# A change to a kernel

A Trainium2 kernel in Tile for eight cores. Each change is traced through the code before it is run; then its result is given, and at the end why.

## The inputs

From the reference program:

~~~python
kernel_name = 'mk_flamingo_gated_d1_seqx_r8_43eec0'
~~~

The reference program's inputs, by name, type and shape, before any split over the cores:

~~~text
x: bfloat16 [4, 256, 256]
ctx_1024: bfloat16 [4, 256, 128]
g_xattn: bfloat16 [1]
g_ffn: bfloat16 [1]
L0_xattn_in_proj_w: bfloat16 [256, 128]
L0_xattn_conv_w: bfloat16 [256, 1, 4]
L0_xattn_conv_b: bfloat16 [256]
L0_xattn_x_proj_w: bfloat16 [40, 256]
L0_xattn_dt_proj_w: bfloat16 [256, 8]
L0_xattn_dt_proj_b: bfloat16 [256]
L0_xattn_A_log: bfloat16 [256, 16]
L0_xattn_D: bfloat16 [256]
L0_ffn_gate_w: bfloat16 [32, 256]
L0_ffn_w_gate_proj: bfloat16 [32, 96, 256]
L0_ffn_w_up_proj: bfloat16 [32, 96, 256]
L0_ffn_w_down_proj: bfloat16 [32, 256, 96]
~~~

## The kernel

This version passes the check below.

~~~python
import dataclasses
import numpy as np
import ml_dtypes
import concourse.bass as bass
from concourse import mybir
from concourse.replica_groups import get_cc_xor_peer_info
AF = mybir.ActivationFunctionType
OP = mybir.AluOpType
BF = mybir.dt.bfloat16
F32 = mybir.dt.float32
FR = mybir.dt.float32r
GROUPS = [list(range(8))]
NEG = -3.0e38
def input_shard_spec():
    b = ("core_a", "core_b")
    e = ("core_a", "core_b", "hbm")
    return {
        "x": (b, "hbm", None),
        "ctx_1024": (b, None, None),
        "L0_xattn_dt_proj_w": ("hbm", None),
        "L0_xattn_dt_proj_b": ("hbm",),
        "L0_xattn_A_log": ("hbm", None),
        "L0_xattn_D": ("hbm",),
        "L0_ffn_w_gate_proj": (e, None, None),
        "L0_ffn_w_up_proj": (e, None, None),
        "L0_ffn_w_down_proj": (e, None, None),
    }
def _tup(p):
    return dataclasses.astuple(p) if dataclasses.is_dataclass(p) else tuple(p)
def _sel():
    c = np.zeros((64, 12, 128), np.float32)
    for j in range(24):
        m = j // 4
        for q in range(128):
            c[32 * (m % 2) + (j * 128 + q) // 96, (m // 2) * 4 + j % 4, q] = 1.0
    return c.astype(ml_dtypes.bfloat16)
def kernel(tc, ins, outs):
    nc = tc.nc
    out = outs[0]
    V, S, G, T = nc.vector, nc.scalar, nc.gpsimd, nc.tensor
    ET = mybir.EngineType
    seldram = nc.inline_tensor(_sel(), name="kselect")
    pid = nc.vector.partition_id()
    hid = pid % 2
    with tc.manual_schedule(engines={ET.PE, ET.Activation, ET.DVE, ET.Pool, ET.SP}):
        _body(tc, nc, ins, out, V, S, G, T, seldram, hid)
def _body(tc, nc, ins, out, V, S, G, T, seldram, hid):
    ET = mybir.EngineType
    with tc.sbuf_pool(name="sb", bufs=1) as sb:
        def t(shape, dt, name):
            return sb.tile(shape, dt, name=name)
        idt = t([128, 128], BF, "idt")
        gbt = t([128, 8], BF, "gbt")
        ctx = t([128, 2, 128], BF, "ctx")
        inw = t([128, 2, 128], BF, "inw")
        cw = t([128, 2, 4], BF, "cw")
        cb = t([128, 2], BF, "cb")
        xpw = t([40, 256], BF, "xpw")
        dtw = t([128, 8], BF, "dtw")
        dtb = t([128, 1], BF, "dtb")
        alog = t([128, 16], BF, "alog")
        dd = t([128, 1], BF, "dd")
        gx = t([128, 1], BF, "gx")
        gf = t([128, 1], BF, "gf")
        xt = t([128, 256], BF, "xt")
        gw = t([32, 256], BF, "gw")
        wgn = t([128, 3, 256], BF, "wgn")
        wun = t([128, 3, 256], BF, "wun")
        wdn = t([128, 2, 4, 96], BF, "wdn")
        sel = t([64, 12, 128], BF, "sel")
        V.memset(idt[:], 1.0)
        V.memset(gbt[:], 1.0)
        warm = t([128, 512], BF, "warm")
        V.memset(warm[:], 0.0)
        G.affine_select(out=idt[:], in_=idt[:], pattern=[[-1, 128]], compare_op=OP.is_equal, fill=0.0, base=0, channel_multiplier=1)
        D = nc.sync.dma_start
        D(out=alog[:], in_=ins["L0_xattn_A_log"][:, :])
        D(out=cw[:], in_=ins["L0_xattn_conv_w"][:].rearrange("(a p) o k -> p a (o k)", p=128))
        D(out=inw[:], in_=ins["L0_xattn_in_proj_w"][:].rearrange("(a p) d -> p a d", p=128))
        D(out=ctx[:], in_=ins["ctx_1024"][0].rearrange("(a p) d -> p a d", p=128))
        D(out=xpw[:], in_=ins["L0_xattn_x_proj_w"][:, :])
        D(out=dtw[:], in_=ins["L0_xattn_dt_proj_w"][:, :])
        D(out=cb[:], in_=ins["L0_xattn_conv_b"][:].rearrange("(a p) -> p a", p=128))
        D(out=dtb[:], in_=ins["L0_xattn_dt_proj_b"][:].unsqueeze(1))
        D(out=wgn[:], in_=ins["L0_ffn_w_gate_proj"][:].rearrange("e i h -> (e i) h").rearrange("(c p) h -> p c h", p=128))
        D(out=wun[:], in_=ins["L0_ffn_w_up_proj"][:].rearrange("e i h -> (e i) h").rearrange("(c p) h -> p c h", p=128))
        D(out=dd[:], in_=ins["L0_xattn_D"][:].unsqueeze(1))
        D(out=xt[:], in_=ins["x"][0])
        for hh in range(2):
            D(out=wdn[:, hh], in_=ins["L0_ffn_w_down_proj"][:].rearrange("e (a p) i -> a p e i", p=128)[hh])
        D(out=gx[:], in_=ins["g_xattn"][:].unsqueeze(0).to_broadcast([128, 1]))
        D(out=gf[:], in_=ins["g_ffn"][:].unsqueeze(0).to_broadcast([128, 1]))
        D(out=gw[:], in_=ins["L0_ffn_gate_w"][:, :])
        D(out=sel[:], in_=seldram[:, :, :])
        ident = idt[:]
        gb = gbt[:]
        mhalf = t([128, 1], F32, "mhalf")
        V.memset(mhalf[:], -0.5)
        ctxT = t([128, 260], FR, "ctxT")
        V.memset(ctxT[:, 0:4].bitcast(F32), 0.0)
        dA = [t([128, 2, 256], F32, f"dA{g}") for g in range(8)]
        for g in range(8):
            V.memset(dA[g][:, :, 0:1], 0.0)
        wgu = t([128, 2, 2, 384], BF, "wgu")
        wdt = t([128, 3, 256], BF, "wdt")
        wguA = t([128, 8, 2, 2, 384], BF, "wguA")
        wdA = t([128, 8, 3, 256], BF, "wdA")
        rx = t([128, 2, 128], BF, "rx")
        oall = t([128, 8, 256], BF, "oall")
        szT = t([128, 2, 128], BF, "szT")
        xs = t([128, 2, 256], FR, "xs")
        Brep = t([128, 256], BF, "Brep")
        Crep = t([128, 256], BF, "Crep")
        dsp = t([128, 256], FR, "dsp")
        du = t([128, 256], BF, "du")
        selA = t([128, 128, 16], FR, "selA")
        selI = t([128, 128, 16], BF, "selI")
        diagD = t([128, 128], FR, "diagD")
        xown = t([128, 256], FR, "xown")
        gwT = t([128, 2, 32], BF, "gwT")
        tgx = t([128, 1], F32, "tgx")
        tgf = t([128, 1], F32, "tgf")
        ysend = t([128, 2, 128], BF, "ysend")
        dbu = [None] * 8
        with tc.psum_pool(name="pf", bufs=1, reuse_waits="tile") as pf, tc.collective(
                replica_groups=GROUPS, shared_outs=[wguA[:], rx[:], wdA[:], oall[:]], sems=4) as cc:
            r_gu, r_y, r_wd, r_o = cc.sems
            bk = lambda i, shape, dt: pf.tile(shape, dt, name=f"bk{i}")
            pct = bk(0, [128, 256], BF)
            pwm = bk(1, [128, 512], F32)
            def dummy(n, w=512):
                for _ in range(n):
                    T.matmul(pwm[:, 0:w], lhsT=warm[:, 0:128], rhs=warm[:, 0:w], start=True, stop=True)
            dummy(7)
            apos = t([128, 16], F32, "apos")
            S.activation(apos[:], alog[:], AF.Exp)
            S.preload_act_table(AF.Silu)
            diag = t([128, 2, 4, 128], BF, "diag")
            for a, eng in ((0, V), (1, G)):
                for k in range(4):
                    eng.tensor_scalar(out=diag[:, a, k, :], in0=ident, scalar1=cw[:, a, k:k + 1], scalar2=None, op0=OP.mult)
            def mk_sel(g):
                G.tensor_tensor(out=selA[:, 32 * g:32 * g + 32], in0=ident[:, 32 * g:32 * g + 32].unsqueeze(2).to_broadcast([128, 32, 16]),
                                in1=apos[:].unsqueeze(1).to_broadcast([128, 32, 16]), op=OP.mult)
            mk_sel(0)
            G.tensor_copy(selI[:, 0:64], ident[:, 0:64].unsqueeze(2).to_broadcast([128, 64, 16]))
            mk_sel(1)
            G.tensor_copy(selI[:, 64:128], ident[:, 64:128].unsqueeze(2).to_broadcast([128, 64, 16]))
            mk_sel(2)
            mk_sel(3)
            G.affine_select(out=gbt[:], in_=gbt[:], pattern=[[-16, 8]], compare_op=OP.is_ge, fill=0.0, base=0, channel_multiplier=1)
            G.affine_select(out=gbt[:], in_=gbt[:], pattern=[[16, 8]], compare_op=OP.is_ge, fill=0.0, base=15, channel_multiplier=-1)
            wk = t([128, 2, 4, 128], FR, "wk")
            pw = [bk(2 + a, [128, 4, 128], F32) for a in range(2)]
            T.matmul(pw[0][:], lhsT=inw[:, 0, :], rhs=diag[:, 0], start=True, stop=True)
            for a in range(2):
                T.transpose(pct[:, a * 128:(a + 1) * 128], ctx[:, a, :], ident)
            T.matmul(pw[1][:], lhsT=inw[:, 1, :], rhs=diag[:, 1], start=True, stop=True)
            pm = bk(5, [128, 1024], BF)
            T.transpose(pm[0:8, 128:256], dtw[:], ident)
            for a in range(2):
                T.transpose(pm[:, a * 40:a * 40 + 40], xpw[:, a * 128:(a + 1) * 128], ident[0:40, 0:40])
            S.copy(wk[:, 0, 0:2], pw[0][:, 0:2])
            V.tensor_copy(wk[:, 0, 2:4], pw[0][:, 2:4])
            S.copy(ctxT[:, 3:259], pct[:])
            V.tensor_copy(wk[:, 1, 2:4], pw[1][:, 2:4])
            S.copy(wk[:, 1, 0:2], pw[1][:, 0:2])
            dtwT = t([8, 128], BF, "dtwT")
            V.tensor_copy(dtwT[:], pm[0:8, 128:256])
            px = [bk(4, [128, 256], F32), bk(7, [128, 256], F32)]
            for a in range(2):
                for k in range(4):
                    T.matmul(px[a][:], lhsT=wk[:, a, k, :], rhs=ctxT[:, k:k + 256], start=k == 0, stop=k == 3)
                S.activation(xs[:, a, :], px[a][:], AF.Silu, bias=cb[:, a:a + 1])
                if a == 0:
                    pd = bk(0, [128, 2, 128], F32)
                    for c in range(2):
                        T.matmul(pd[:, c, :], lhsT=xpw[0:8, c * 128:(c + 1) * 128], rhs=dtwT[:], start=True, stop=True)
            S.preload_act_table(AF.Softplus)
            wdp = t([128, 2, 128], FR, "wdp")
            V.tensor_copy(wdp[:], pd[:])
            wbc = t([128, 2, 2, 8, 16], FR, "wbc")
            for a in range(2):
                V.tensor_copy(wbc[:, a], pm[:, a * 40 + 8:a * 40 + 40].rearrange("p (s n) -> p s n", s=2).unsqueeze(2).to_broadcast([128, 2, 8, 16]))
            pdt = bk(6, [128, 256], F32)
            for a in range(2):
                T.matmul(pdt[:], lhsT=wdp[:, a, :], rhs=xs[:, a, :], start=a == 0, stop=a == 1)
            S.activation(dsp[:], pdt[:], AF.Softplus, bias=dtb[:, 0:1])
            S.preload_act_table(AF.Exp)
            pbc = bk(1, [128, 2, 256], F32)
            for s in range(2):
                for a in range(2):
                    T.matmul(pbc[:, s, :], lhsT=wbc[:, a, s].rearrange("p c n -> p (c n)"), rhs=xs[:, a, :], start=a == 0, stop=a == 1)
            pt = [None] * 3
            for i, src in enumerate((wgn, wun)):
                pt[i] = bk(2 + i, [128, 2, 384], BF)
                for hh in range(2):
                    for c in range(3):
                        T.transpose(pt[i][:, hh, c * 128:(c + 1) * 128], src[:, c, hh * 128:(hh + 1) * 128], ident)
            V.tensor_copy(xown[:], xs[:].bitcast(F32)[:, bass.ds(hid, 1), :].rearrange("p a f -> p (a f)"))
            V.tensor_copy(Brep[:], pbc[:, 0, :])
            V.tensor_copy(Crep[:], pbc[:, 1, :])
            V.tensor_tensor(out=du[:], in0=dsp[:].bitcast(F32), in1=xown[:].bitcast(F32), op=OP.mult)
            def mk_pa(g):
                pa = bk((7, 4, 1)[g % 3], [128, 2, 256], F32)
                for q in range(2):
                    k = 2 * g + q
                    T.matmul(pa[:, q, :], lhsT=selA[:, 8 * k:8 * k + 8, :].rearrange("p c n -> p (c n)"), rhs=dsp[:], start=True, stop=True)
                return pa
            def mk_pu(g):
                pu = bk((5, 0)[g % 2], [128, 2, 256], F32)
                for q in range(2):
                    k = 2 * g + q
                    T.matmul(pu[:, q, :], lhsT=selI[:, 8 * k:8 * k + 8, :].rearrange("p c n -> p (c n)"), rhs=du[:], start=True, stop=True)
                return pu
            pas, pus = {}, {}
            pas[0] = mk_pa(0)
            pus[0] = mk_pu(0)
            pus[1] = mk_pu(1)
            pas[1] = mk_pa(1)
            bB = Brep[:].unsqueeze(1).to_broadcast([128, 2, 256])
            bC = Crep[:].unsqueeze(1).to_broadcast([128, 2, 256])
            py = [bk((6, 2)[lh], [128, 128], F32) for lh in range(2)]
            dbu = [t([128, 2, 256], BF, f"dbu{g}") for g in range(8)]
            dub = [t([128, 2, 256], BF, f"dub{g}") for g in range(8)]
            hs = [t([128, 2, 256], BF, f"hs{g}") for g in range(8)]
            hc = [t([128, 2, 256], BF, f"hc{g}") for g in range(8)]
            S.activation(dA[0][:, :, 1:256], pas[0][:, :, 1:256], AF.Exp, scale=-1.0)
            V.tensor_copy(wgu[:, 0], pt[0][:])
            V.tensor_tensor(out=dbu[0][:], in0=pus[0][:], in1=bB, op=OP.mult)
            V.tensor_copy(wgu[:, 1], pt[1][:])
            cc.remote_dma_broadcast_einops(
                wguA[:].rearrange("p r a b c -> p r (a b c)"), wgu[:].rearrange("p a b c -> p (a b c)"), remote_sem=r_gu, repeat="R p f -> S p R f")
            st = t([128, 6], F32, "st")
            mv = t([128, 2], F32, "mv")
            rstd = t([128, 1], F32, "rstd")
            nmr = t([128, 1], F32, "nmr")
            pool_hc = (1, 3, 5)
            def hmul(g):
                (G if g in pool_hc else V).tensor_tensor(out=hc[g][:], in0=hs[g][:], in1=bC, op=OP.mult)
            def ymm(g):
                for lh in range(2):
                    for q in range(2):
                        k = 2 * g + q
                        T.matmul(py[lh][:, 8 * k:8 * k + 8], lhsT=hc[g][:, q, lh * 128:(lh + 1) * 128], rhs=gb, start=False, stop=k == 15, skip_group_check=True)
            for g in range(8):
                if g + 2 < 8:
                    pus[g + 2] = mk_pu(g + 2)
                    pas[g + 2] = mk_pa(g + 2)
                    S.copy(dub[g + 2][:], pus[g + 2][:])
                    G.tensor_tensor(out=dbu[g + 2][:], in0=dub[g + 2][:], in1=bB, op=OP.mult)
                if g + 1 < 8:
                    S.activation(dA[g + 1][:, :, 1:256], pas[g + 1][:, :, 1:256], AF.Exp, scale=-1.0)
                V.tensor_tensor_scan(out=hs[g][:].rearrange("p a b -> p (a b)"), data0=dA[g][:].rearrange("p a b -> p (a b)"),
                                     data1=dbu[g][:].rearrange("p a b -> p (a b)"), initial=0.0, op0=OP.mult, op1=OP.add)
                if g == 0:
                    V.tensor_tensor(out=dbu[1][:], in0=pus[1][:], in1=bB, op=OP.mult)
                    V.tensor_scalar(out=diagD[:], in0=ident, scalar1=dd[:, 0:1], scalar2=None, op0=OP.mult)
                    for lh in range(2):
                        T.matmul(py[lh][:], lhsT=xown[:, lh * 128:(lh + 1) * 128], rhs=diagD[:], start=True, stop=False, skip_group_check=True)
                if g >= 1:
                    hmul(g - 1)
                if g >= 2:
                    ymm(g - 2)
                if g == 1:
                    pwd = bk(3, [128, 3, 256], BF)
                    for hh in range(2):
                        for c in range(3):
                            T.transpose(pwd[:, c, hh * 128:(hh + 1) * 128], wdn[:, hh].rearrange("p e i -> p (e i)")[:, c * 128:(c + 1) * 128], ident)
                    S.copy(wdt[:], pwd[:])
                    V.bn_stats(st[:], xt[:])
                if g == 2:
                    V.bn_aggr(mv[:], st[:])
                if g == 3:
                    V.tensor_scalar(out=rstd[:], in0=mv[:, 1:2], scalar1=1e-5, scalar2=None, op0=OP.add)
                    G.tensor_tensor(out=rstd[:], in0=rstd[:], in1=mhalf[:], op=OP.pow)
                if g == 5:
                    V.tensor_scalar(out=nmr[:], in0=mv[:, 0:1], scalar1=rstd[:, 0:1], scalar2=-1.0, op0=OP.mult, op1=OP.mult)
                if g == 6:
                    szb = t([128, 256], BF, "szb")
                    S.activation(szb[:], xt[:], AF.Silu, bias=nmr[:, 0:1], scale=rstd[:, 0:1])
                    S.activation(tgx[:], gx[:], AF.Tanh)
                    S.activation(tgf[:], gf[:], AF.Tanh)
                    pms = bk(3, [128, 1024], BF)
                    for a in range(2):
                        T.transpose(pms[:, a * 128:(a + 1) * 128], szb[:, a * 128:(a + 1) * 128], ident)
                    for a in range(2):
                        T.transpose(pms[:, 512 + a * 32:544 + a * 32], gw[:, a * 128:(a + 1) * 128], ident[0:32, 0:32])
                    S.activation(szT[:].rearrange("p a c -> p (a c)"), pms[:, 0:256], AF.Copy, scale=tgx[:, 0:1])
                    S.copy(gwT[:].rearrange("p a c -> p (a c)"), pms[:, 512:576])
            hmul(7)
            ymm(6)
            ymm(7)
            pwm = bk(7, [128, 512], F32)
            dummy(9)
            for lh in range(2):
                V.tensor_tensor(out=ysend[:, lh, :], in0=py[lh][:], in1=szT[:, lh, :], op=OP.mult)
            for arm in tc.SwitchCoreId([ET.Pool], n=128):
                lg = arm.logical
                for dst_h in ((lg % 2) ^ 1, lg % 2):
                    p = get_cc_xor_peer_info(lg, dst_h ^ (lg % 2), node_id_4=arm.node_id_4)
                    pid_, rid_, mask_ = _tup(p)
                    cc.remote_dma(rx[:, lg % 2, :], ysend[:, dst_h, :], remote_sem=r_y, pid=pid_, routing_id=rid_, dma_engine_mask=mask_)
            cc.remote_dma_broadcast_einops(wdA[:].rearrange("p r a c -> p r (a c)"), wdt[:].rearrange("p a c -> p (a c)"), remote_sem=r_wd, repeat="R p f -> S p R f")
            cc.wait_inc(r_gu, 16, acquire=[wguA[:]])
            cc.wait_inc(r_y, 32, acquire=[rx[:]])
            x1 = t([128, 256], F32, "x1")
            V.tensor_tensor(out=x1[:], in0=xt[:], in1=rx[:].rearrange("p a c -> p (a c)"), op=OP.add)
            st2 = t([128, 6], F32, "st2")
            mv2 = t([128, 2], F32, "mv2")
            rs2 = t([128, 1], F32, "rs2")
            V.bn_stats(st2[:], x1[:])
            V.bn_aggr(mv2[:], st2[:])
            V.tensor_scalar(out=rs2[:], in0=mv2[:, 1:2], scalar1=1e-5, scalar2=None, op0=OP.add)
            G.tensor_tensor(out=rs2[:], in0=rs2[:], in1=mhalf[:], op=OP.pow)
            xn = t([128, 256], BF, "xn")
            V.tensor_scalar(out=xn[:], in0=x1[:], scalar1=mv2[:, 0:1], scalar2=rs2[:, 0:1], op0=OP.subtract, op1=OP.mult)
            pxn = bk(3, [128, 1024], BF)
            for a in range(2):
                T.transpose(pxn[:, a * 128:(a + 1) * 128], xn[:, a * 128:(a + 1) * 128], ident)
            xnT = t([128, 2, 128], BF, "xnT")
            V.tensor_copy(xnT[:].rearrange("p a c -> p (a c)"), pxn[:, 0:256])
            po = bk(0, [128, 256], F32)
            lg = bk(6, [128, 4, 128], F32)
            for a in range(2):
                T.matmul(lg[:, 0, 0:32], lhsT=xnT[:, a, :], rhs=gwT[:, a, :], start=a == 0, stop=a == 1)
            lgs = lg[:, 0, 0:32]
            mx = t([128, 8], F32, "mx")
            V.max(mx[:], lgs)
            nhm = t([128, 1], F32, "nhm")
            V.tensor_scalar(out=nhm[:], in0=mx[:, 0:1], scalar1=-0.5, scalar2=None, op0=OP.mult)
            lgm = t([128, 32], F32, "lgm")
            V.match_replace(lgm[:], mx[:], lgs, NEG)
            th = t([128, 32], F32, "th")
            S.activation(th[:], lgs, AF.Tanh, bias=nhm[:, 0:1], scale=0.5)
            om = t([128, 32], F32, "om")
            V.tensor_scalar(out=om[:], in0=th[:], scalar1=-1.0, scalar2=1.0, op0=OP.mult, op1=OP.add)
            V.reciprocal(om[:], om[:])
            ex = t([128, 32], F32, "ex")
            V.scalar_tensor_tensor(out=ex[:], in0=th[:], scalar=1.0, in1=om[:], op0=OP.add, op1=OP.mult)
            em = t([128, 32], F32, "em")
            ssum = t([128, 1], F32, "ssum")
            V.scalar_tensor_tensor(out=em[:], in0=lgm[:], scalar=NEG, in1=ex[:], op0=OP.is_equal, op1=OP.mult, accum_out=ssum[:])
            rsum = t([128, 1], F32, "rsum")
            V.reciprocal(rsum[:], ssum[:])
            wts = t([128, 2, 32], BF, "wts")
            V.tensor_scalar(out=wts[:], in0=em[:].unsqueeze(1).to_broadcast([128, 2, 32]), scalar1=rsum[:, 0:1], scalar2=tgf[:, 0:1], op0=OP.mult, op1=OP.mult)
            wtT = t([64, 128], BF, "wtT")
            sgs, t1s, wbs = {}, {}, {}
            def gu(m):
                pg = bk((5, 7)[m % 2], [128, 4, 128], F32)
                pu2 = bk((1, 4)[m % 2], [128, 4, 128], F32)
                for i, pp in enumerate((pg, pu2)):
                    for q in range(4):
                        j = 4 * m + q
                        r, c = j // 3, j % 3
                        for hh in range(2):
                            T.matmul(pp[:, q, :], lhsT=wguA[:, r, i, hh, c * 128:(c + 1) * 128], rhs=xnT[:, hh, :], start=hh == 0, stop=hh == 1)
                sg = sb.tile([128, 4, 128], BF, name="sg", bufs=3)
                S.activation(sg[:], pg[:], AF.Silu)
                t1s[m] = sb.tile([128, 4, 128], BF, name="t1", bufs=6)
                V.tensor_tensor(out=t1s[m][:], in0=pu2[:], in1=sg[:], op=OP.mult)
            def wb(m):
                pwb = [bk((2, 6)[i], [128, 4, 128], F32) for i in range(2)]
                for q in range(4):
                    for i in range(2):
                        T.matmul(pwb[i][:, q, :], lhsT=sel[32 * i:32 * i + 32, 2 * m + q, :], rhs=wtT[32 * i:32 * i + 32, :], start=True, stop=True)
                for i in range(2):
                    wbs[m + i] = sb.tile([128, 4, 128], BF, name="wb", bufs=4)
                    S.copy(wbs[m + i][:], pwb[i][:])
            def down(m):
                hT = sb.tile([128, 4, 128], BF, name="hT", bufs=3)
                (G if m in (1, 2, 3) else V).tensor_tensor(out=hT[:], in0=t1s[m][:], in1=wbs[m][:], op=OP.mult)
                for q in range(4):
                    j = 4 * m + q
                    r, c = j // 3, j % 3
                    T.matmul(po[:], lhsT=hT[:, q, :], rhs=wdA[:, r, c, :], start=j == 0, stop=j == 23)
            cc.wait_inc(r_wd, 16, acquire=[wdA[:]])
            gu(0)
            gu(1)
            gu(2)
            T.transpose(pxn[0:64, 256:384], wts[:].rearrange("p a e -> p (a e)"), ident)
            V.tensor_copy(wtT[:], pxn[0:64, 256:384])
            wb(0)
            gu(3)
            down(0)
            wb(2)
            gu(4)
            down(1)
            gu(5)
            down(2)
            wb(4)
            down(3)
            down(4)
            down(5)
            osend = t([128, 256], BF, "osend")
            V.tensor_tensor(out=osend[:], in0=po[:], in1=x1[:], op=OP.add)
            cc.remote_dma_broadcast_einops(oall[:], osend[:], remote_sem=r_o, repeat="R p f -> S p R f")
            cc.wait_inc(r_o, 16, acquire=[oall[:]])
        for b in range(4):
            eng = nc.sync if b % 2 == 0 else nc.scalar
            eng.dma_start(out=out[b].rearrange("(r p) f -> p r f", p=128), in_=oall[:, 2 * b:2 * b + 2, :])
~~~

## The check

Each version is built for the chip and then run in the instruction-level simulator with its race detector on. The run must end, and the outputs must be finite and agree with the reference within bounds. A version can fail by a data race, a semaphore race, a deadlock, NaN or inf, wrong values, a read of memory that it has not written, or a refusal by the build. The simulator fills memory that was never written with NaN and refuses most reads of bytes that still belong to an earlier tile. Tile gives a tile its slot at its first write; tiles of one tag take their slots in the order in which the code first writes them, while other ready work may be reordered; a deadlock over slots is found when the kernel is built. The race detector takes semaphore waits and drains, with what follows from them, as order. Queue order serves between TensorE's matmuls and transposes, except in the row-tile case below; on another engine it does not order a compute instruction's write after an earlier compute instruction's read, whatever the distance. It also counts as data races, when nothing orders them, two engines on one PSUM bank and 32-partition quadrant, reads included; two matmuls from different row tiles of one tiling mode into one bank and quadrant; and two Pool instructions in which different Q7 cores both read or both write the same 16 partitions, the cores being counted from each operand's start partition. A wait on an engine's compute instruction covers its earlier compute instructions. Most reads of SBUF or PSUM bytes last written under another tensor's name are refused, padding included.

## Change 1, to the kernel above

~~~diff
--- before.py
+++ after.py
@@ -81,11 +81,11 @@
         D(out=xpw[:], in_=ins["L0_xattn_x_proj_w"][:, :])
         D(out=dtw[:], in_=ins["L0_xattn_dt_proj_w"][:, :])
         D(out=cb[:], in_=ins["L0_xattn_conv_b"][:].rearrange("(a p) -> p a", p=128))
+        D(out=xt[:], in_=ins["x"][0])
         D(out=dtb[:], in_=ins["L0_xattn_dt_proj_b"][:].unsqueeze(1))
         D(out=wgn[:], in_=ins["L0_ffn_w_gate_proj"][:].rearrange("e i h -> (e i) h").rearrange("(c p) h -> p c h", p=128))
         D(out=wun[:], in_=ins["L0_ffn_w_up_proj"][:].rearrange("e i h -> (e i) h").rearrange("(c p) h -> p c h", p=128))
         D(out=dd[:], in_=ins["L0_xattn_D"][:].unsqueeze(1))
-        D(out=xt[:], in_=ins["x"][0])
         for hh in range(2):
             D(out=wdn[:, hh], in_=ins["L0_ffn_w_down_proj"][:].rearrange("e (a p) i -> a p e i", p=128)[hh])
         D(out=gx[:], in_=ins["g_xattn"][:].unsqueeze(0).to_broadcast([128, 1]))
@@ -131,43 +131,41 @@
             def dummy(n, w=512):
                 for _ in range(n):
                     T.matmul(pwm[:, 0:w], lhsT=warm[:, 0:128], rhs=warm[:, 0:w], start=True, stop=True)
-            dummy(7)
+            dummy(6)
             apos = t([128, 16], F32, "apos")
             S.activation(apos[:], alog[:], AF.Exp)
             S.preload_act_table(AF.Silu)
             diag = t([128, 2, 4, 128], BF, "diag")
-            for a, eng in ((0, V), (1, G)):
+            for a in range(2):
                 for k in range(4):
-                    eng.tensor_scalar(out=diag[:, a, k, :], in0=ident, scalar1=cw[:, a, k:k + 1], scalar2=None, op0=OP.mult)
-            def mk_sel(g):
+                    V.tensor_scalar(out=diag[:, a, k, :], in0=ident, scalar1=cw[:, a, k:k + 1], scalar2=None, op0=OP.mult)
+            G.tensor_copy(selI[:, 0:64], ident[:, 0:64].unsqueeze(2).to_broadcast([128, 64, 16]))
+            G.tensor_copy(selI[:, 64:128], ident[:, 64:128].unsqueeze(2).to_broadcast([128, 64, 16]))
+            for g in range(4):
                 G.tensor_tensor(out=selA[:, 32 * g:32 * g + 32], in0=ident[:, 32 * g:32 * g + 32].unsqueeze(2).to_broadcast([128, 32, 16]),
                                 in1=apos[:].unsqueeze(1).to_broadcast([128, 32, 16]), op=OP.mult)
-            mk_sel(0)
-            G.tensor_copy(selI[:, 0:64], ident[:, 0:64].unsqueeze(2).to_broadcast([128, 64, 16]))
-            mk_sel(1)
-            G.tensor_copy(selI[:, 64:128], ident[:, 64:128].unsqueeze(2).to_broadcast([128, 64, 16]))
-            mk_sel(2)
-            mk_sel(3)
             G.affine_select(out=gbt[:], in_=gbt[:], pattern=[[-16, 8]], compare_op=OP.is_ge, fill=0.0, base=0, channel_multiplier=1)
             G.affine_select(out=gbt[:], in_=gbt[:], pattern=[[16, 8]], compare_op=OP.is_ge, fill=0.0, base=15, channel_multiplier=-1)
             wk = t([128, 2, 4, 128], FR, "wk")
-            pw = [bk(2 + a, [128, 4, 128], F32) for a in range(2)]
-            T.matmul(pw[0][:], lhsT=inw[:, 0, :], rhs=diag[:, 0], start=True, stop=True)
+            pw = [[bk((2, 3, 4, 6)[2 * a + c], [128, 2, 128], F32) for c in range(2)] for a in range(2)]
+            for c in range(2):
+                T.matmul(pw[0][c][:], lhsT=inw[:, 0, :], rhs=diag[:, 0, 2 * c:2 * c + 2], start=True, stop=True)
             for a in range(2):
                 T.transpose(pct[:, a * 128:(a + 1) * 128], ctx[:, a, :], ident)
-            T.matmul(pw[1][:], lhsT=inw[:, 1, :], rhs=diag[:, 1], start=True, stop=True)
+            for c in range(2):
+                T.matmul(pw[1][c][:], lhsT=inw[:, 1, :], rhs=diag[:, 1, 2 * c:2 * c + 2], start=True, stop=True)
             pm = bk(5, [128, 1024], BF)
             T.transpose(pm[0:8, 128:256], dtw[:], ident)
             for a in range(2):
                 T.transpose(pm[:, a * 40:a * 40 + 40], xpw[:, a * 128:(a + 1) * 128], ident[0:40, 0:40])
-            S.copy(wk[:, 0, 0:2], pw[0][:, 0:2])
-            V.tensor_copy(wk[:, 0, 2:4], pw[0][:, 2:4])
+            S.copy(wk[:, 0, 0:2], pw[0][0][:])
+            V.tensor_copy(wk[:, 0, 2:4], pw[0][1][:])
             S.copy(ctxT[:, 3:259], pct[:])
-            V.tensor_copy(wk[:, 1, 2:4], pw[1][:, 2:4])
-            S.copy(wk[:, 1, 0:2], pw[1][:, 0:2])
+            V.tensor_copy(wk[:, 1, 2:4], pw[1][1][:])
+            S.copy(wk[:, 1, 0:2], pw[1][0][:])
             dtwT = t([8, 128], BF, "dtwT")
             V.tensor_copy(dtwT[:], pm[0:8, 128:256])
-            px = [bk(4, [128, 256], F32), bk(7, [128, 256], F32)]
+            px = [bk(7, [128, 256], F32), bk(2, [128, 256], F32)]
             for a in range(2):
                 for k in range(4):
                     T.matmul(px[a][:], lhsT=wk[:, a, k, :], rhs=ctxT[:, k:k + 256], start=k == 0, stop=k == 3)
@@ -193,14 +191,27 @@
                     T.matmul(pbc[:, s, :], lhsT=wbc[:, a, s].rearrange("p c n -> p (c n)"), rhs=xs[:, a, :], start=a == 0, stop=a == 1)
             pt = [None] * 3
             for i, src in enumerate((wgn, wun)):
-                pt[i] = bk(2 + i, [128, 2, 384], BF)
+                pt[i] = bk(3 + i, [128, 2, 384], BF)
                 for hh in range(2):
                     for c in range(3):
                         T.transpose(pt[i][:, hh, c * 128:(c + 1) * 128], src[:, c, hh * 128:(hh + 1) * 128], ident)
+            st = t([128, 6], F32, "st")
+            mv = t([128, 2], F32, "mv")
+            rstd = t([128, 1], F32, "rstd")
+            nmr = t([128, 1], F32, "nmr")
+            V.bn_stats(st[:], xt[:])
             V.tensor_copy(xown[:], xs[:].bitcast(F32)[:, bass.ds(hid, 1), :].rearrange("p a f -> p (a f)"))
+            V.bn_aggr(mv[:], st[:])
             V.tensor_copy(Brep[:], pbc[:, 0, :])
+            V.tensor_scalar(out=rstd[:], in0=mv[:, 1:2], scalar1=1e-5, scalar2=None, op0=OP.add)
+            G.tensor_tensor(out=rstd[:], in0=rstd[:], in1=mhalf[:], op=OP.pow)
+            G.tensor_scalar(out=diagD[:], in0=ident, scalar1=dd[:, 0:1], scalar2=None, op0=OP.mult)
+            V.tensor_copy(wgu[:, 0], pt[0][:])
+            V.tensor_copy(wgu[:, 1], pt[1][:])
+            cc.remote_dma_broadcast_einops(
+                wguA[:].rearrange("p r a b c -> p r (a b c)"), wgu[:].rearrange("p a b c -> p (a b c)"), remote_sem=r_gu, repeat="R p f -> S p R f")
+            V.tensor_tensor(out=du[:], in0=dsp[:].bitcast(F32), in1=xown[:].bitcast(F32), op=OP.mult)
             V.tensor_copy(Crep[:], pbc[:, 1, :])
-            V.tensor_tensor(out=du[:], in0=dsp[:].bitcast(F32), in1=xown[:].bitcast(F32), op=OP.mult)
             def mk_pa(g):
                 pa = bk((7, 4, 1)[g % 3], [128, 2, 256], F32)
                 for q in range(2):
@@ -214,27 +225,34 @@
                     T.matmul(pu[:, q, :], lhsT=selI[:, 8 * k:8 * k + 8, :].rearrange("p c n -> p (c n)"), rhs=du[:], start=True, stop=True)
                 return pu
             pas, pus = {}, {}
+            bB = Brep[:].unsqueeze(1).to_broadcast([128, 2, 256])
+            bC = Crep[:].unsqueeze(1).to_broadcast([128, 2, 256])
+            dbu = [t([128, 2, 256], BF, f"dbu{g}") for g in range(8)]
+            dub = [None] * 2 + [t([128, 2, 256], BF, f"dub{g}") for g in range(2, 8)]
+            hs = [t([128, 2, 256], BF, f"hs{g}") for g in range(8)]
+            hc = [t([128, 2, 256], BF, f"hc{g}") for g in range(8)]
+            def mk_dA(g):
+                S.activation(dA[g][:, :, 1:256], pas[g][:, :, 1:256], AF.Exp, scale=-1.0)
+            def mk_dub(g):
+                S.copy(dub[g][:], pus[g][:])
+            def mk_dbu(g):
+                G.tensor_tensor(out=dbu[g][:], in0=dub[g][:], in1=bB, op=OP.mult)
             pas[0] = mk_pa(0)
             pus[0] = mk_pu(0)
             pus[1] = mk_pu(1)
             pas[1] = mk_pa(1)
-            bB = Brep[:].unsqueeze(1).to_broadcast([128, 2, 256])
-            bC = Crep[:].unsqueeze(1).to_broadcast([128, 2, 256])
+            pas[2] = mk_pa(2)
+            mk_dA(0)
+            V.tensor_tensor(out=dbu[0][:], in0=pus[0][:], in1=bB, op=OP.mult)
+            V.tensor_scalar(out=nmr[:], in0=mv[:, 0:1], scalar1=rstd[:, 0:1], scalar2=-1.0, op0=OP.mult, op1=OP.mult)
+            pus[2] = mk_pu(2)
             py = [bk((6, 2)[lh], [128, 128], F32) for lh in range(2)]
-            dbu = [t([128, 2, 256], BF, f"dbu{g}") for g in range(8)]
-            dub = [t([128, 2, 256], BF, f"dub{g}") for g in range(8)]
-            hs = [t([128, 2, 256], BF, f"hs{g}") for g in range(8)]
-            hc = [t([128, 2, 256], BF, f"hc{g}") for g in range(8)]
-            S.activation(dA[0][:, :, 1:256], pas[0][:, :, 1:256], AF.Exp, scale=-1.0)
-            V.tensor_copy(wgu[:, 0], pt[0][:])
-            V.tensor_tensor(out=dbu[0][:], in0=pus[0][:], in1=bB, op=OP.mult)
-            V.tensor_copy(wgu[:, 1], pt[1][:])
-            cc.remote_dma_broadcast_einops(
-                wguA[:].rearrange("p r a b c -> p r (a b c)"), wgu[:].rearrange("p a b c -> p (a b c)"), remote_sem=r_gu, repeat="R p f -> S p R f")
-            st = t([128, 6], F32, "st")
-            mv = t([128, 2], F32, "mv")
-            rstd = t([128, 1], F32, "rstd")
-            nmr = t([128, 1], F32, "nmr")
+            for lh in range(2):
+                T.matmul(py[lh][:], lhsT=xown[:, lh * 128:(lh + 1) * 128], rhs=diagD[:], start=True, stop=False, skip_group_check=True)
+            mk_dub(2)
+            mk_dbu(2)
+            mk_dA(1)
+            mk_dA(2)
             pool_hc = (1, 3, 5)
             def hmul(g):
                 (G if g in pool_hc else V).tensor_tensor(out=hc[g][:], in0=hs[g][:], in1=bC, op=OP.mult)
@@ -244,39 +262,27 @@
                         k = 2 * g + q
                         T.matmul(py[lh][:, 8 * k:8 * k + 8], lhsT=hc[g][:, q, lh * 128:(lh + 1) * 128], rhs=gb, start=False, stop=k == 15, skip_group_check=True)
             for g in range(8):
-                if g + 2 < 8:
-                    pus[g + 2] = mk_pu(g + 2)
-                    pas[g + 2] = mk_pa(g + 2)
-                    S.copy(dub[g + 2][:], pus[g + 2][:])
-                    G.tensor_tensor(out=dbu[g + 2][:], in0=dub[g + 2][:], in1=bB, op=OP.mult)
-                if g + 1 < 8:
-                    S.activation(dA[g + 1][:, :, 1:256], pas[g + 1][:, :, 1:256], AF.Exp, scale=-1.0)
                 V.tensor_tensor_scan(out=hs[g][:].rearrange("p a b -> p (a b)"), data0=dA[g][:].rearrange("p a b -> p (a b)"),
                                      data1=dbu[g][:].rearrange("p a b -> p (a b)"), initial=0.0, op0=OP.mult, op1=OP.add)
                 if g == 0:
                     V.tensor_tensor(out=dbu[1][:], in0=pus[1][:], in1=bB, op=OP.mult)
-                    V.tensor_scalar(out=diagD[:], in0=ident, scalar1=dd[:, 0:1], scalar2=None, op0=OP.mult)
-                    for lh in range(2):
-                        T.matmul(py[lh][:], lhsT=xown[:, lh * 128:(lh + 1) * 128], rhs=diagD[:], start=True, stop=False, skip_group_check=True)
                 if g >= 1:
                     hmul(g - 1)
                 if g >= 2:
                     ymm(g - 2)
-                if g == 1:
+                if g + 3 < 8:
+                    pus[g + 3] = mk_pu(g + 3)
+                    pas[g + 3] = mk_pa(g + 3)
+                    mk_dub(g + 3)
+                    mk_dbu(g + 3)
+                    mk_dA(g + 3)
+                if g == 2:
                     pwd = bk(3, [128, 3, 256], BF)
                     for hh in range(2):
                         for c in range(3):
                             T.transpose(pwd[:, c, hh * 128:(hh + 1) * 128], wdn[:, hh].rearrange("p e i -> p (e i)")[:, c * 128:(c + 1) * 128], ident)
                     S.copy(wdt[:], pwd[:])
-                    V.bn_stats(st[:], xt[:])
-                if g == 2:
-                    V.bn_aggr(mv[:], st[:])
-                if g == 3:
-                    V.tensor_scalar(out=rstd[:], in0=mv[:, 1:2], scalar1=1e-5, scalar2=None, op0=OP.add)
-                    G.tensor_tensor(out=rstd[:], in0=rstd[:], in1=mhalf[:], op=OP.pow)
                 if g == 5:
-                    V.tensor_scalar(out=nmr[:], in0=mv[:, 0:1], scalar1=rstd[:, 0:1], scalar2=-1.0, op0=OP.mult, op1=OP.mult)
-                if g == 6:
                     szb = t([128, 256], BF, "szb")
                     S.activation(szb[:], xt[:], AF.Silu, bias=nmr[:, 0:1], scale=rstd[:, 0:1])
                     S.activation(tgx[:], gx[:], AF.Tanh)
@@ -327,17 +333,58 @@
             lgs = lg[:, 0, 0:32]
             mx = t([128, 8], F32, "mx")
             V.max(mx[:], lgs)
+            pgs, pu2s, t1s, wbs, hTs = {}, {}, {}, {}, {}
+            def gu(m):
+                pgs[m] = bk((5, 7)[m % 2], [128, 4, 128], F32)
+                pu2s[m] = bk((1, 4)[m % 2], [128, 4, 128], F32)
+                for i, pp in enumerate((pgs[m], pu2s[m])):
+                    for q in range(4):
+                        j = 4 * m + q
+                        r, c = j // 3, j % 3
+                        for hh in range(2):
+                            T.matmul(pp[:, q, :], lhsT=wguA[:, r, i, hh, c * 128:(c + 1) * 128], rhs=xnT[:, hh, :], start=hh == 0, stop=hh == 1)
+            sgs = {}
+            def silu(m):
+                sgs[m] = sb.tile([128, 4, 128], BF, name="sg", bufs=3)
+                S.activation(sgs[m][:], pgs[m][:], AF.Silu)
+            def t1(m):
+                t1s[m] = sb.tile([128, 4, 128], BF, name="t1", bufs=6)
+                V.tensor_tensor(out=t1s[m][:], in0=pu2s[m][:], in1=sgs[m][:], op=OP.mult)
+            pwbs = {}
+            def wb(m):
+                for i in range(2):
+                    pwbs[m + i] = bk((2, 6)[i], [128, 4, 128], F32)
+                for q in range(4):
+                    for i in range(2):
+                        T.matmul(pwbs[m + i][:, q, :], lhsT=sel[32 * i:32 * i + 32, 2 * m + q, :], rhs=wtT[32 * i:32 * i + 32, :], start=True, stop=True)
+            def wbc_(m):
+                wbs[m] = sb.tile([128, 4, 128], BF, name="wb", bufs=4)
+                S.copy(wbs[m][:], pwbs[m][:])
+            def hmulT(m):
+                hTs[m] = sb.tile([128, 4, 128], BF, name="hT", bufs=4)
+                V.tensor_tensor(out=hTs[m][:], in0=t1s[m][:], in1=wbs[m][:], op=OP.mult)
+            def down(m):
+                for q in range(4):
+                    j = 4 * m + q
+                    r, c = j // 3, j % 3
+                    T.matmul(po[:], lhsT=hTs[m][:, q, :], rhs=wdA[:, r, c, :], start=j == 0, stop=j == 23)
+            gu(0)
+            gu(1)
             nhm = t([128, 1], F32, "nhm")
             V.tensor_scalar(out=nhm[:], in0=mx[:, 0:1], scalar1=-0.5, scalar2=None, op0=OP.mult)
             lgm = t([128, 32], F32, "lgm")
             V.match_replace(lgm[:], mx[:], lgs, NEG)
             th = t([128, 32], F32, "th")
             S.activation(th[:], lgs, AF.Tanh, bias=nhm[:, 0:1], scale=0.5)
+            silu(0)
             om = t([128, 32], F32, "om")
             V.tensor_scalar(out=om[:], in0=th[:], scalar1=-1.0, scalar2=1.0, op0=OP.mult, op1=OP.add)
             V.reciprocal(om[:], om[:])
             ex = t([128, 32], F32, "ex")
             V.scalar_tensor_tensor(out=ex[:], in0=th[:], scalar=1.0, in1=om[:], op0=OP.add, op1=OP.mult)
+            silu(1)
+            t1(0)
+            gu(2)
             em = t([128, 32], F32, "em")
             ssum = t([128, 1], F32, "ssum")
             V.scalar_tensor_tensor(out=em[:], in0=lgm[:], scalar=NEG, in1=ex[:], op0=OP.is_equal, op1=OP.mult, accum_out=ssum[:])
@@ -346,51 +393,40 @@
             wts = t([128, 2, 32], BF, "wts")
             V.tensor_scalar(out=wts[:], in0=em[:].unsqueeze(1).to_broadcast([128, 2, 32]), scalar1=rsum[:, 0:1], scalar2=tgf[:, 0:1], op0=OP.mult, op1=OP.mult)
             wtT = t([64, 128], BF, "wtT")
-            sgs, t1s, wbs = {}, {}, {}
-            def gu(m):
-                pg = bk((5, 7)[m % 2], [128, 4, 128], F32)
-                pu2 = bk((1, 4)[m % 2], [128, 4, 128], F32)
-                for i, pp in enumerate((pg, pu2)):
-                    for q in range(4):
-                        j = 4 * m + q
-                        r, c = j // 3, j % 3
-                        for hh in range(2):
-                            T.matmul(pp[:, q, :], lhsT=wguA[:, r, i, hh, c * 128:(c + 1) * 128], rhs=xnT[:, hh, :], start=hh == 0, stop=hh == 1)
-                sg = sb.tile([128, 4, 128], BF, name="sg", bufs=3)
-                S.activation(sg[:], pg[:], AF.Silu)
-                t1s[m] = sb.tile([128, 4, 128], BF, name="t1", bufs=6)
-                V.tensor_tensor(out=t1s[m][:], in0=pu2[:], in1=sg[:], op=OP.mult)
-            def wb(m):
-                pwb = [bk((2, 6)[i], [128, 4, 128], F32) for i in range(2)]
-                for q in range(4):
-                    for i in range(2):
-                        T.matmul(pwb[i][:, q, :], lhsT=sel[32 * i:32 * i + 32, 2 * m + q, :], rhs=wtT[32 * i:32 * i + 32, :], start=True, stop=True)
-                for i in range(2):
-                    wbs[m + i] = sb.tile([128, 4, 128], BF, name="wb", bufs=4)
-                    S.copy(wbs[m + i][:], pwb[i][:])
-            def down(m):
-                hT = sb.tile([128, 4, 128], BF, name="hT", bufs=3)
-                (G if m in (1, 2, 3) else V).tensor_tensor(out=hT[:], in0=t1s[m][:], in1=wbs[m][:], op=OP.mult)
-                for q in range(4):
-                    j = 4 * m + q
-                    r, c = j // 3, j % 3
-                    T.matmul(po[:], lhsT=hT[:, q, :], rhs=wdA[:, r, c, :], start=j == 0, stop=j == 23)
-            cc.wait_inc(r_wd, 16, acquire=[wdA[:]])
-            gu(0)
-            gu(1)
-            gu(2)
+            t1(1)
             T.transpose(pxn[0:64, 256:384], wts[:].rearrange("p a e -> p (a e)"), ident)
             V.tensor_copy(wtT[:], pxn[0:64, 256:384])
             wb(0)
+            silu(2)
+            wbc_(0)
+            wbc_(1)
+            t1(2)
             gu(3)
+            hmulT(0)
+            silu(3)
+            hmulT(1)
+            t1(3)
+            cc.wait_inc(r_wd, 16, acquire=[wdA[:]])
             down(0)
+            gu(4)
             wb(2)
-            gu(4)
+            silu(4)
+            wbc_(2)
+            wbc_(3)
+            t1(4)
             down(1)
+            hmulT(2)
             gu(5)
+            hmulT(3)
+            silu(5)
+            wb(4)
+            t1(5)
             down(2)
-            wb(4)
+            wbc_(4)
+            wbc_(5)
             down(3)
+            hmulT(4)
+            hmulT(5)
             down(4)
             down(5)
             osend = t([128, 256], BF, "osend")
~~~

### Trace

1. The diff, in order.
- The `xt` load moves up the SP queue; same tile, same bytes.
- `dummy(7)` becomes `dummy(6)`: bank 1, `pwm`.
- `diag[:, 1]` moves from Pool to Vector. Pool now writes `selI` (two copies) before `selA` (four products).
- `pw` becomes four 1 KiB tiles in banks 2, 3, 4, 6; four matmuls and four copies follow it. `px` goes from banks 4, 7 to 7, 2.
- `pt` moves from banks 2, 3 to 3, 4.
- `st`, `mv`, `rstd`, `nmr`, `diagD`, the `wgu` copies and the r_gu broadcast move ahead of `du`; `diagD` goes to Pool.
- The scan loop gets a prologue to depth 3 (`pas[2]`, `pus[2]`, `dub[2]`, `dbu[2]`, `dA[1]`, `dA[2]`, and the start of `py`). `pwd` is at g=2, the `szb` block at g=5. `dub[0]` and `dub[1]` are gone.
- The tail splits `gu`, `wb`, `down` into `gu/silu/t1`, `wb/wbc_`, `hmulT/down`. Tag hT has 4 slots. The r_wd wait moves to just before `down(0)`.

2. Start of the kernel. Does each `wk` quarter get the right data? `pw[a][c]` is `inw[:, a]` against `diag[:, a, 2c:2c+2]`, so taps 2c and 2c+1. `wk[:, 0, 0:2]` takes `pw[0][0]`, `2:4` takes `pw[0][1]`, `wk[:, 1, 2:4]` takes `pw[1][1]`, `0:2` takes `pw[1][0]`. All eight taps are covered. Scalar and Vector now read separate banks. `V.tensor_scalar` over bf16 `ident` with a [128, 1] bf16 scalar is legal on Vector.

3. Early banks, each new tile against the last reader of the old one.
- Bank 7: `px[0]` is the first tile there.
- Bank 2: `px[1]` follows `pw[0][0]`, last read by `S.copy(wk[:, 0, 0:2], ...)`, written earlier.
- Bank 0: `pd` follows `pct`, read by `S.copy(ctxT...)`.
- Bank 6: `pdt` follows `pw[1][1]`, read by Vector into `wk[:, 1, 2:4]`.
- Bank 1: `pbc` follows the dummy matmuls, which nobody reads.
- Banks 3 and 4: `pt[0]` and `pt[1]` follow `pw[0][1]` and `pw[1][0]`, both copied out.
No first write stands before an old reader in the code, so no slot wait points forward here.

4. Prologue banks. `mk_pa` uses (7, 4, 1), `mk_pu` uses (5, 0).
- `pas[0]`, bank 7, after `px[0]`, read by its Silu.
- `pus[0]`, bank 5, after `pm`, last read by the `wbc` copies.
- `pus[1]`, bank 0, after `pd`, read into `wdp`.
- `pas[1]`, bank 4, after `pt[1]`. This is the sharp one: bank 4 now holds `pt[1]`. Its reader is `V.tensor_copy(wgu[:, 1], pt[1][:])`, which this change places before `mk_pa(1)`. Had that copy stayed below, the slot wait would have pointed forward in the code.
- `pas[2]`, bank 1, after `pbc`; `Brep` and `Crep` are copied above.
- `pus[2]`, bank 5, after `pus[0]`; `dbu[0]`, its only reader, stands three lines higher.
- `py`, banks 6 and 2, after `pdt` (softplus) and `px[1]` (Silu).
These close.

5. Could Vector and Pool wait on each other? Vector: `mv`, `Brep`, `rstd` add, `wgu` twice, `du`, `Crep`, `dbu[0]`, `nmr`. Pool: pow, `diagD`, broadcast, then `dbu[2]`. Pow needs the `rstd` add; the broadcast needs the `wgu` copies; `nmr` needs pow, which sits ahead of the broadcast on Pool. Each dependency points to an earlier line. The `wgu` copies need transposes that TensorE issues before `mk_pa(0)`, so nothing there waits on `du`. The broadcast lands in `wguA`, which no local instruction writes; `wgu` is not rewritten. No cycle.

6. `diagD` on Pool: operands are `ident`, `dd` and an FR output in SBUF, no PSUM. Pool already writes FR in `selA` and ran `tensor_scalar` with a bf16 pointer scalar. All operands start at partition 0, so each Q7 core keeps its own 16 partitions.

7. Scan loop.
- g=0: scan 0 reads `dA[0]`, `dbu[0]`. Vector then reads `pus[1]` (bank 0) into `dbu[1]`; afterwards `pus[3]` takes bank 0 and `pas[3]` takes bank 7 (`pas[0]` read by `mk_dA(0)`).
- g=1: scan 1 has `dbu[1]` and `dA[1]`. `pus[4]` takes bank 5 after `mk_dub(2)`, `pas[4]` bank 4 after `mk_dA(1)`.
- g=2: `pas[5]` takes bank 1 after `mk_dA(2)`; `pwd` takes bank 3 after `pt[0]`.
- g=4: `pus[7]` and `pas[7]`, the last.
- g=5: no new pair; `pms` takes bank 3 after `S.copy(wdt[:], pwd[:])`; `nmr`, `rstd` and `xt` are ready for `szb`.
- g=7: scan, `hmul(6)`, `ymm(5)`.
Every `dbu[g]` and `dA[g]` is made before scan g, including column 0 by the early memset. `dub[0]` and `dub[1]` are `None`, and `mk_dub` is called for 2 to 7 only.

8. Is the `py` accumulation disturbed? Each `start=True` matmul covers all 128 columns of its own tile; between it and `ymm(7)` no other tile is put in bank 2 or 6. The Trainium skill's PSUM page says such a start clears bits over its whole bank, so sharing would matter; here there is none.

9. Tail banks.
- `gu(0)`: banks 5 and 1, after `pus[6]` (copied to `dub[6]`) and `pas[5]`. `gu(1)`: banks 7 and 4, after `pwm` and `pas[7]`.
- `gu(2)`: banks 5, 1; `silu(0)` and `t1(0)` precede it.
- `gu(3)`: `silu(1)`, `t1(1)` precede. `gu(4)`: `silu(2)`, `t1(2)`. `gu(5)`: `silu(3)`, `t1(3)`.
- `wb(0)`: bank 6 after `lg`, whose readers `V.max`, `match_replace` and `th` are above; bank 2 after `py[1]`. `wb(2)` follows `wbc_(0)`, `wbc_(1)`; `wb(4)` follows `wbc_(2)`, `wbc_(3)`.
The two row tiles in `wb` write different banks, 2 and 6, so the row-tile rule is kept.

10. Tail slots. sg has 3: `silu(3)` reuses slot 0 after `t1(0)`, `silu(4)` after `t1(1)`, `silu(5)` after `t1(2)`. t1 has 6 for 6. wb has 4: `wbc_(4)` and `wbc_(5)` need `hmulT(0)` and `hmulT(1)`, both far above. hT has 4: `hmulT(4)` needs `down(0)`, `hmulT(5)` needs `down(1)`; both precede. SBUF growth is at most 1 KiB.

11. Are gate weights read before arrival? The r_gu wait with `acquire=[wguA[:]]` still precedes x1. `wdA` is first read in `down(0)`, right after `cc.wait_inc(r_wd, 16, acquire=[wdA[:]])`. Counts per semaphore are unchanged (16, 32, 16, 16), one wait each. All sends those waits need are issued before them, so cores cannot hold each other.

12. Values. `down` runs 0 to 5, so j=0 starts and j=23 stops `po` in bank 0, which no later tile takes. hT products move from Pool to Vector with the same bf16 operands in SBUF. The `em`/`wts` chain keeps its order. Every matmul pairs the same indices as before.

13. Weighing: no fault was found. The riskiest new access is `pas[1]` in bank 4 over `pt[1]`; it is closed by `V.tensor_copy(wgu[:, 1], pt[1][:])` now standing above it. What remains is unseen builder behaviour around the earlier broadcast. The forecast is that the version passes.

Verdict before the run: it passes the check (chance of passing: 91 in 100).

### Result

The version passed the check.

## Why change 1 passed

A near version failed with a data race:

~~~text
concourse.bass_interp.WorkerRaceCondition: Worker process crashed during simulation: 1 (exit code 1), 2 (exit code 1), 4 (exit code 1), 5 (exit code 1), 6 (exit code 1), 7 (exit code 1), 8 (exit code 1)
Worker 1 raised bass_rust.RaceCondition: Multi-core race on wdA_166: prior op issued by core 0, current op issued by core 0 (detected on core 0)
READ(wdA_166) without proper synchronization with prior op WRITE(wdA_166) that updates collective_2_88 to 10, but this READ only waited on collective_2_88 >= 0.
[cut]
~~~

From that version to this one:

~~~diff
--- before.py
+++ after.py
@@ -407,4 +407,5 @@
             hmulT(1)
             t1(3)
+            cc.wait_inc(r_wd, 16, acquire=[wdA[:]])
             down(0)
             gu(4)
~~~

The easiest place to break is the move of the `wdA` acquire. The change drops the line from above `gu(0)` and sets `cc.wait_inc(r_wd, 16, acquire=[wdA[:]])` directly above `down(0)`. `wdA` is filled by the pushes of all eight cores, this core's own included, from `cc.remote_dma_broadcast_einops(wdA[:]...`; the write in the message was issued by core 0 and detected on core 0. By default `cc.wait_inc` executes nothing; it makes this core's later reads of the acquired buffer wait for the count. Its place relative to the first read therefore decides. The first read is in `down(0)`: `rhs=wdA[:, r, c, :]`. Between the old and new places stand `gu`, `silu`, `t1`, `wb`, `wbc_`, `hmulT` and the lines that make `wts` and `wtT`, none of which touches `wdA`, so nothing is left uncovered.

The near version differs by that one line. Its message names a READ of `wdA_166` that "only waited on collective_2_88 >= 0" against a WRITE raising that semaphore to 10; the read is one of the `down` matmuls, the only readers of `wdA` in the code. With the line present they wait for 16, two from each of eight senders.

The banks hold too: `V.tensor_copy(wgu[:, 1], pt[1][:])` stands above `mk_pa(1)`, which reuses bank 4.

On a chip. No chip run of this version is shown, and a pass in the simulator leaves that open.

The trace in hindsight. The forecast was right. Step 11 decided it: it found the first `wdA` read in `down(0)`, just behind the wait. Step 4 settles the other real risk, bank 4. Three slips leave the verdict untouched. Step 4 puts `dbu[0]` "three lines higher" than `pus[2]`; it stands two lines higher. Step 1 lists `nmr` among what moves ahead of `du`, but only its tile call does; the instruction that writes `nmr` stands below `dbu[0]`, as step 5 has it. Step 5 says that no local instruction writes `wguA`, which leaves out this core's own push, one of the eight that make up the count of 16. Step 13 left open the earlier broadcast; the pass settles it in the simulator.

To carry over. When a `cc.wait_inc` with `acquire=` is moved down, check that no read of the acquired buffer stands between its old and new places and that the line still precedes the first one.
